# A change to a kernel

A Trainium2 kernel in raw Bass. Each change is traced through the code before it is run; then its result is given, and at the end why.

## The inputs

From the reference program:

~~~python
kernel_name = 'mk_seq_postln_d1_jaxref_r4_eec7fc'
_drawn_inputs = setup_inputs
def setup_inputs(seed: int=0):
    np.random.seed(seed)
    _w = jnp.asarray
    def _L0_attn_setup():
        import jax, jax.numpy as jnp
        import numpy as np
        B, T, C = (2, 512, 256)
        N_HEAD = 16
        HEAD_DIM = C // N_HEAD
        ATTN_MODE = 'local'
        LOCAL_ATTN_CTX = 64
        def build_mask(n, attn_mode, local_attn_ctx):
            i = jnp.arange(n)[:, None]
            j = jnp.arange(n)[None, :]
            causal = j <= i
            if attn_mode == 'all':
                return causal
            if attn_mode == 'local':
                return causal & (j >= i - local_attn_ctx)
            if attn_mode == 'strided':
                return causal & (j % local_attn_ctx == 0)
            raise ValueError(attn_mode)
        key = jax.random.key(seed)
        k1, k2, k3 = jax.random.split(key, 3)
        s = 0.02
        return {'x': jax.random.normal(k1, (B, T, C), dtype=jnp.float32), 'W_attn': jax.random.normal(k2, (C, 3 * C), dtype=jnp.float32) * s, 'b_attn': jnp.zeros((3 * C,), dtype=jnp.float32), 'W_proj': jax.random.normal(k3, (C, C), dtype=jnp.float32) * s, 'b_proj': jnp.zeros((C,), dtype=jnp.float32)}
    _L0_attn_in = _L0_attn_setup()
    def _L0_ffn_setup():
        import jax, jax.numpy as jnp
        import numpy as np
        LN_EPS = 1e-12
        key = jax.random.key(seed)
        ks = jax.random.split(key, 8)
        B, S, H, I, E = (4, 512, 256, 1024, 8)
        sH = 1.0 / np.sqrt(H)
        sI = 1.0 / np.sqrt(I)
        return {'hidden_states': jax.random.normal(ks[0], (B, S, H), dtype=jnp.float32), 'Wr': jax.random.uniform(ks[1], (E, H), jnp.float32, -sH, sH), 'W1': jax.random.uniform(ks[2], (E, H, I), jnp.float32, -sH, sH), 'b1': jax.random.uniform(ks[3], (E, I), jnp.float32, -sH, sH), 'Wo': jax.random.uniform(ks[4], (I, H), jnp.float32, -sI, sI), 'bo': jax.random.uniform(ks[5], (H,), jnp.float32, -sI, sI), 'gamma': jnp.ones((H,), jnp.float32), 'beta': jnp.zeros((H,), jnp.float32)}
    _L0_ffn_in = _L0_ffn_setup()
    _d = {'L0_attn_x': _L0_attn_in['x'], 'L0_attn_W_attn': _L0_attn_in['W_attn'], 'L0_attn_b_attn': _L0_attn_in['b_attn'], 'L0_attn_W_proj': _L0_attn_in['W_proj'], 'L0_attn_b_proj': _L0_attn_in['b_proj'], 'L0_ffn_Wr': _L0_ffn_in['Wr'], 'L0_ffn_W1': _L0_ffn_in['W1'], 'L0_ffn_b1': _L0_ffn_in['b1'], 'L0_ffn_Wo': _L0_ffn_in['Wo'], 'L0_ffn_bo': _L0_ffn_in['bo'], 'L0_ffn_gamma': _L0_ffn_in['gamma'], 'L0_ffn_beta': _L0_ffn_in['beta']}
    _x0 = _d['L0_attn_x']
    _d['L0_attn_x'] = jax.random.normal(jax.random.fold_in(jax.random.key(seed), 1), (2, 2048, 256), dtype=_x0.dtype)
    del _x0
    return _d
def setup_inputs(seed=0):
    import zlib
    import numpy as np
    out = dict(_drawn_inputs(seed))
    spreads = {'L0_attn_b_attn': (0.0, 0.1),
     'L0_attn_b_proj': (0.0, 0.1),
     'L0_ffn_gamma': (1.0, 0.2),
     'L0_ffn_beta': (0.0, 0.1)}
    factors = {'L0_attn_W_attn': 3.177, 'L0_ffn_b1': 8.0, 'L0_ffn_bo': 5.907}
    for name, (base, spread) in spreads.items():
        noise = np.random.default_rng([zlib.crc32(name.encode()), seed]).standard_normal(out[name].shape)
        drawn = base * np.exp(spread * noise) if base else spread * noise
        out[name] = jnp.asarray(drawn.astype(out[name].dtype))
    for name, factor in factors.items():
        out[name] = (out[name] * factor).astype(out[name].dtype)
    return out
~~~

## The kernel

This version passes the check below. Parts that the changes do not touch are left out, as marked.

~~~python
import concourse.bass as bass
from concourse import mybir
from contextlib import ExitStack
def attention_then_routed_ffn(
    nc: bass.Bass,
    x: bass.AP,
    w_attn: bass.AP,
    b_attn: bass.AP,
    w_proj: bass.AP,
    b_proj: bass.AP,
    w_router: bass.AP,
    w1: bass.AP,
# ... lines 13 to 18 left out
):
    f32, f16, bf16 = mybir.dt.float32, mybir.dt.float16, mybir.dt.bfloat16
    i32, u32 = mybir.dt.int32, mybir.dt.uint32
    ALU = mybir.AluOpType
    ACT = mybir.ActivationFunctionType
    AX = mybir.AxisListType
    P = 128
    B, T, C = x.shape
    E, _, I = w1.shape
    N = B * T
    HEADS = 16
    HD = C // HEADS
    BLK = 64
    SCALE = float(HD) ** -0.5
    TILES = N // P
    SEQ = T // P
    CC = C // P
    CH = HEADS // CC
    PAIRS = CH // 2
# ... lines 38 to 44 stand in the diff
    MASKED = -1e30
    ROW = C + 1
    NO_TOKEN = 1 << 20
    UNITS = E * CC
    assert UNITS * 2 == TILES and TILES % 2 == 0 and SLOT_TILES % 2 == 1
    x_rows = x.rearrange("b (t p) c -> (b t) p c", p=P)
# ... lines 51 to 57 stand in the diff
    ctx = ExitStack()
    with ctx:
        def sb(name, shape, dt):
            return ctx.enter_context(nc.sbuf_tensor(name, shape, dt))
        def sem(name):
            return ctx.enter_context(nc.semaphore(name))
# ... lines 64 to 67 left out
        wa = [sb(f"wa_{s}", [P, CC, 3 * C], f16) for s in ("hi", "lo")]
        wp = [sb(f"wp_{s}", [P, CC, C], f16) for s in ("hi", "lo")]
        wo = [sb(f"wo_{s}", [P, IC, C], f16) for s in ("hi", "lo")]
        w1s = [sb(f"w1_{s}", [P, UNITS, I], f16) for s in ("hi", "lo")]
# ... lines 72 to 83 left out
        ident = sb("ident", [P, P], f32)
# ... lines 85 to 88 left out
        before = sb("before", [P, P], bf16)
        ones_b = sb("ones_b", [P, P], bf16)
        fill = sb("fill", [P, ROW], f32)
        power, zero, eps_outer, eps_ffn = (sb(n, [P, 1], f32) for n in ("power", "zero", "eps_outer", "eps_ffn"))
        xin = [sb(f"xin{k}", [P, C], f32) for k in range(2)]
        xres = [sb(f"xres{k}", [P, C], f32) for k in range(2)]
        xT = [sb(f"xT_{s}", [P, CC, P], f16) for s in ("hi", "lo")]
# ... lines 96 to 102 left out
        probs = [sb(f"probs{u}", [P, PAIRS, P], f32) for u in range(UNITS_T)]
        rden = sb("rden", [P, CC, 2 * PAIRS], f32)
        att = sb("att", [P, 2, CC, PAIRS, HD], f32)
        attT = [sb(f"attT_{s}", [P, 2, 2, BLK], f16) for s in ("hi", "lo")]
        y = sb("y", [P, C], f32)
        stats = sb("stats", [P, 6], f32)
# ... lines 109 to 154 stand in the diff
        stats_a = sb("stats_a", [P, 6], f32)
# ... lines 156 to 160 left out
        rs_a = sb("rs_a", [P, 1], f32)
        rs_b = sb("rs_b", [P, 1], f32)
        ps = ctx.enter_context(nc.psum_tensor("ps", [P, 8, 512], f32))
# ... lines 164 to 169 stand in the diff
        ps_o = ps[:, 6:6 + CC, 0:2 * PAIRS * 2 * (HD + 1)].rearrange("p c (n o) -> p c n o", o=2 * (HD + 1))
        ps_h = [ps[:, 2 * k:2 * k + 2, :] for k in range(2)]
        ps_y = [ps[:, 4 + k, 0:C] for k in range(2)]
        ps_sx = [ps[:, 6 + k, 0:CC * P].rearrange("p (k t) -> p k t", k=CC) for k in range(2)]
# ... lines 174 to 180 stand in the diff
        setupT_done, setupT_out = sem("setupT_done"), sem("setupT_out")
        xT_done, xh_done, xl_done = sem("xT_done"), sem("xh_done"), sem("xl_done")
        qk_done, qkh_done, qkl_done = sem("qk_done"), sem("qkh_done"), sem("qkl_done")
        kcar_done = sem("kcar_done")
        v_done, v_out, vlow_done, vhigh_done = sem("v_done"), sem("v_out"), sem("vlow_done"), sem("vhigh_done")
        s_done, mx_done, diag_done, st_done = sem("s_done"), sem("mx_done"), sem("diag_done"), sem("st_done")
        exp_done, pv_done = sem("exp_done"), sem("pv_done")
        rden_done, att_done, attT_done = sem("rden_done"), sem("att_done"), sem("attT_done")
# ... lines 189 to 199 stand in the diff
        sT_done, sh_done, sl_done = sem("sT_done"), sem("sh_done"), sem("sl_done")
        h_done, g_done, hh_done, hl_done = sem("h_done"), sem("g_done"), sem("hh_done"), sem("hl_done")
        ffn_done, y2_done, bna_done, mva_done = sem("ffn_done"), sem("y2_done"), sem("bna_done"), sem("mva_done")
# ... lines 203 to 206 left out
        out_st = [sem(f"out_st{k}") for k in range(2)]
        ATTN_LOADS, FFN_LOADS = 6, 6
        N_CONSTS = 1
        def apart(eng):
            eng.wait_ge(attn_w_ld, 16 * ATTN_LOADS)
        def variant(t):
            if isinstance(t, int):
# ... lines 214 to 228 stand in the diff
            body(0, 0, 0, True, True, True, False)
            body(1, 1, 0, True, True, True, True)
# ... lines 231 to 234 left out
            last = SLOT_TILES - 1
# ... lines 236 to 240 left out
        def _(sp):
# ... lines 242 to 245 left out
            sp.dma_start(bv[:, :], b_attn[2 * C:3 * C].unsqueeze(0).broadcast_to([P, C])).then_inc(attn_w_ld, 16)
            for o in range(2):
                sp.dma_start(wp_in[:, o, :], w_proj.rearrange("(n o d) c -> o n d c", o=2, d=HD)[o])\
# ... lines 249 to 256 stand in the diff
                    sp.dma_start(xin[p][:, :], x_rows[t + 2]).then_inc(xin_ld[p], 16)
                wait(sp, y_done, t - 1)
                sp.dma_start(xres[p][:, :], x_rows[t]).then_inc(xres_ld[p], 16)
                if p == 0:
                    wait(sp, w1l_done, 2 * hf)
                    sp.dma_start(w1_in[:, :], w1_units[hf]).then_inc(w1_ld, 16)
            for t in range(3):
                body(t, t % 2, t // 2)
            with sp.Fori(0, (TILES - 6) // 2) as i:
                body(2 * i + 3, 1, i + 1)
# ... lines 267 to 288 stand in the diff
                loads(2 * i + 3, 1, i + 1)
# ... lines 290 to 295 left out
        def _(pool):
            step = [0]
            def link(ins):
                step[0] += 1
                ins.then_inc(consts_step, 1)
                pool.wait_ge(consts_step, step[0])
            link(nc.gpsimd.memset(ident[:, :], 0.0))
            link(nc.gpsimd.affine_select(out=ident[:, :], in_=ident[:, :], compare_op=ALU.not_equal, fill=1.0,
# ... lines 304 to 310 stand in the diff
            link(nc.gpsimd.affine_select(out=band[:, :], in_=band[:, :], compare_op=ALU.is_ge, fill=0.0,
                                         base=HD - 1, pattern=[[HD, CH]], channel_multiplier=-1))
# ... lines 313 to 315 left out
            for e in range(2):
                r = slice(BLK * e, BLK * e + BLK)
                for sign, base in ((1, 0), (-1, BLK)):
                    link(nc.gpsimd.affine_select(
                        out=mask_q[r, :, :], in_=mask_q[r, :, :], compare_op=ALU.is_ge, fill=MASKED,
                        base=base, pattern=[[0, 2], [sign, P]], channel_multiplier=-sign))
# ... lines 322 to 326 left out
            nc.gpsimd.memset(k_[0][:, :, :, 0:BLK], 0.0)
# ... lines 328 to 346 stand in the diff
                    nc.gpsimd.tensor_tensor(k_[1 - p][:, :, :, 0:BLK], k_[p][:, :, :, P:P + BLK],
                                            zero[:, :].unsqueeze(2).unsqueeze(3).broadcast_to([P, 2, CC, BLK]),
                                            ALU.add)\
                        .then_inc(kcar_done, 1)
                def diagonals(u):
                    pool.wait_ge(mx_done, 4 * t + u + 1)
                    wait(pool, st_done, 4 * t + u - 1)
                    nc.gpsimd.tensor_tensor(
                        diag[u % 2][:, :, :], ident_b[:, :].unsqueeze(1).broadcast_to([P, PAIRS, P]),
                        mx[u % 2][:, :].unsqueeze(2).broadcast_to([P, PAIRS, P]), ALU.mult).then_inc(diag_done, 1)
                if cur:
                    diagonals(0)
                if prv:
                    pool.wait_ge(xres_ld[1 - p], 16 * (hf + p))
                    nc.gpsimd.tensor_tensor(xres[1 - p][:, :], xres[1 - p][:, :], bp[:, :], ALU.add)\
                        .then_inc(xrb_done, 1)
                if cur:
                    diagonals(1)
                    diagonals(2)
                if prv:
                    pool.wait_ge(mv_done, t)
                    wait(pool, x1_done, t - 1)
                    nc.gpsimd.tensor_tensor(veps[:, :], meanvar[:, 1:2], eps_outer[:, :], ALU.add)\
                        .then_inc(veps_done, 1)
                    pool.wait_ge(veps_done, t)
# ... lines 372 to 390 stand in the diff
                    pool.wait_ge(mva_done, j)
# ... lines 392 to 403 left out
                if norm:
# ... lines 405 to 409 left out
                    nc.gpsimd.tensor_tensor(rs_b[:, :], ve_b[:, :], power[:, :], ALU.pow)\
                        .then_inc(rsb_done, 1)
# ... lines 412 to 421 stand in the diff
        @block.scalar
        def _(act):
# ... lines 424 to 433 left out
            nc.scalar.activation(wp[0][:, :, :], wp_in[:, :, :], ACT.Copy, scale=W_UP).then_inc(whi_done, 1)
            act.wait_ge(ffn_w_ld, 16 * FFN_LOADS)
            nc.scalar.activation(wo[0][:, :, :], wo_in[:, :, :], ACT.Copy, scale=W_UP).then_inc(whi_done, 1)
# ... lines 437 to 443 stand in the diff
                    nc.scalar.activation(xT[0][:, :, :], ps_x, ACT.Copy).then_inc(xh_done, 1)
                if prv:
# ... lines 446 to 479 left out
                if prv:
                    act.wait_ge(x1T_done, t)
# ... lines 482 to 488 stand in the diff
                    act.wait_ge(sT_done, j + 3)
                    wait(act, h_done, 2 * j + 2)
                    nc.scalar.activation(sT[p][0][:, :, :], ps_sx[p], ACT.Copy).then_inc(sh_done, 1)
# ... lines 492 to 510 left out
        def _(dve):
# ... lines 512 to 519 left out
            nc.vector.scalar_tensor_tensor(wp[1][:, :, :], wp_in[:, :, :], W_UP, wp[0][:, :, :],
                                           ALU.mult, ALU.subtract).then_inc(wlo_done, 1)
# ... lines 522 to 528 stand in the diff
                    nc.vector.tensor_reduce(mx[u % 2][:, :], ps_s[u % 2].rearrange("p (a k) -> p a k", k=P),
                                            AX.X, ALU.max).then_inc(mx_done, 1)
                def spread(s):
                    for n in range(CH):
                        last = nc.vector.tensor_scalar(
# ... lines 534 to 536 left out
                if prv:
# ... lines 538 to 545 left out
                    for e in range(2):
                        r, own = slice(BLK * e, BLK * e + BLK), e * (HD + 1)
                        for c in range(CC):
                            last = nc.vector.tensor_tensor(
                                att[r, :, c, :, :].rearrange("p b a d -> p b a d"),
                                ps_o[r, c, :, own:own + HD].rearrange("p (b a) d -> p b a d", b=2),
# ... lines 552 to 566 stand in the diff
                    nc.vector.tensor_tensor(attT[1][:, :, :, :], ps_aT, attT[0][:, :, :, :], ALU.subtract)\
                        .then_inc(al_done, 1)
# ... lines 569 to 584 left out
                if prv:
                    dve.wait_ge(proj_done, t)
                    dve.wait_ge(xrb_done, t)
# ... lines 588 to 595 stand in the diff
                    apart(dve)
# ... lines 597 to 611 stand in the diff
                    spread(1).then_inc(qbd_done, 1)
# ... lines 613 to 615 left out
                    wait(dve, vhigh_done, t)
                    nc.vector.scalar_tensor_tensor(
                        v_cur[1 - p][:, :, 0:HD], ps_m[:, 0:C].rearrange("p (h d) -> p h d", h=HEADS), W_DOWN,
                        bv[:, :].rearrange("p (h d) -> p h d", h=HEADS), ALU.mult, ALU.add).then_inc(v_out, 1)
            walk_tokens(dve, body)
# ... lines 621 to 664 stand in the diff
                    a, b = half * IC // 2, (half + 1) * IC // 2
# ... lines 666 to 704 left out
                    nc.vector.bn_aggr(mv_b[:, :], stats_b[:, :]).then_inc(mvb_done, 1)
# ... lines 706 to 711 stand in the diff
                                            ALU.subtract, ALU.mult).then_inc(fin_done, 1)
            walk_slots(dve, body3)
        @block.tensor
        def _(pe):
            mm = nc.tensor.matmul
            def product(dst, left, right, start=True, stop=True):
                terms = [(l, r) for k in range(len(left)) for l, r in
                         ((left[k][0], right[k][0]), (left[k][1], right[k][0]), (left[k][0], right[k][1]))]
                for n, (l, r) in enumerate(terms):
                    last = mm(dst, l, r, start=start and n == 0, stop=stop and n == len(terms) - 1)
# ... lines 722 to 724 left out
            for k in range(CC):
                nc.tensor.transpose(ps[:, 1, k * E:(k + 1) * E], wr_in[:, k * P:(k + 1) * P], ident[0:E, 0:E])
# ... lines 727 to 733 stand in the diff
# ... lines 734 to 762 left out
                def values(u):
# ... lines 764 to 769 left out
                    for a in range(PAIRS):
                        h0 = CH * c + 2 * a
                        last = mm(ps_o[:, c, b * PAIRS + a, :], probs[u][:, a, :],
# ... lines 773 to 775 left out
                if cur:
                    scores(0)
                if nxt:
                    pe.wait_ge(xin_ld[1 - p], 16 * (hf + p + 1))
                    wait(pe, x1T_out, t - 1)
                    for k in range(CC):
                        last = nc.tensor.transpose(ps_x[:, k, :], xin[1 - p][:, k * P:(k + 1) * P], ident[:, :])
                    last.then_inc(xT_done, 1)
                if cur:
                    scores_t(0)
                    scores(1)
                if prv:
                    pe.wait_ge(att_done, t)
                    wait(pe, lg_out, t - 1)
                    for b in range(2):
                        last = nc.tensor.transpose(ps_m[:, b * P:(b + 1) * P],
# ... lines 792 to 794 left out
                if nxt:
# ... lines 796 to 798 left out
                    for m in range(2 * CC):
                        cols = slice(m * P, (m + 1) * P)
                        mm(ps_qk[:, m, :], bqk[:, cols], ones16[:, :], start=True, stop=False)
                        last = product(ps_qk[:, m, :], [(wa[0][:, k, cols], wa[1][:, k, cols]) for k in range(CC)],
                                       [(xT[0][:, k, :], xT[1][:, k, :]) for k in range(CC)], start=False)
# ... lines 804 to 809 stand in the diff
                        pe.wait_ge(wlo_done, 4)
                    product(ps_m[:, 0:C], [tuple(attT[s][:, e, :, :].rearrange("p b q -> p (b q)") for s in range(2))
                                            for e in range(2)],
                            [(wp[0][:, e, :], wp[1][:, e, :]) for e in range(2)]).then_inc(proj_done, 1)
                if cur:
# ... lines 815 to 823 left out
# ... lines 824 to 829 stand in the diff
                if cur:
                    values(2)
                if prv:
# ... lines 833 to 839 stand in the diff
                if prv:
                    pe.wait_ge(x1T_out, t)
                    wait(pe, v_out, t + 2 if nxt else 0)
                    for k in range(CC):
# ... lines 844 to 853 stand in the diff
                    pe.wait_ge(xa_ld[p], 16 * (hf + 2))
                    wait(pe, sl_done, j + 1)
                    for k in range(CC):
                        last = nc.tensor.transpose(ps_sx[p][:, k, :], xa[p][:, k * P:(k + 1) * P], ident[:, :])
# ... lines 858 to 913 left out
~~~

## The check

Each version is built for the chip and then run in the instruction-level simulator with its race detector on. The run must end, and the outputs must be finite and agree with the reference within bounds. A version can fail by a data race, a semaphore race, a deadlock, NaN or inf, wrong values, a read of memory that it has not written, or a refusal by the build. The simulator fills memory that was never written with NaN and refuses most reads of bytes that still belong to an earlier tile.

## Change 1, to the kernel above

~~~diff
--- before.py
+++ after.py
@@ -38,7 +38,8 @@
     UNITS_T = CC * 2
     IC = I // P
     SLOT_TILES = TILES + E - 1
-    SLOTS = SLOT_TILES * P
+    REGION = N + P
+    SLOTS = E * REGION + (E - 1) * P
     W_UP = 64.0
     W_DOWN = 1.0 / W_UP
     EPS_OUTER, EPS_FFN = 1e-5, 1e-12
@@ -51,7 +52,6 @@
     out_rows = out.rearrange("b t c -> (b t) c")
     w1_units = w1.rearrange("e (k p) i -> (e k) p i", p=P)
     slots = nc.dram_tensor("slots", [SLOTS, ROW], f32, kind="Internal").ap()
-    slot_tiles = slots.rearrange("(j p) c -> j p c", p=P)
     def wait(eng, sem, count):
         if not isinstance(count, int) or count > 0:
             eng.wait_ge(sem, count)
@@ -109,46 +109,44 @@
         meanvar = sb("meanvar", [P, 2], f32)
         veps = sb("veps", [P, 1], f32)
         rstd = sb("rstd", [P, 1], f32)
-        x1 = sb("x1", [P, C], f32)
         x1T = sb("x1T", [P, CC, P], f32)
-        rows = sb("rows", [P, TILES, ROW], f32)
-        logits = sb("logits", [P, TILES, E], f32)
-        slab = [t[:, :, :].rearrange("p a q -> p (a q)")[:, n * TILES * E:(n + 1) * TILES * E]
-                for t in probs for n in range(2)]
+        row = [sb(f"row{k}", [P, ROW], f32) for k in range(2)]
+        two_tiles = sb("two_tiles", [P, 1], f32)
+        logits = [sb(f"logits{k}", [P, E], f32) for k in range(2)]
         desc = sb("desc", [P, E], f32)
-        top = sb("top", [P, TILES], f32)
-        hit = slab[0].rearrange("p (t e) -> p t e", e=E)
-        pick = slab[1].rearrange("p (t e) -> p t e", e=E)
-        first = sb("first", [P, TILES], f32)
-        onehot = sb("onehot", [P, TILES, E], bf16)
-        in_tile = slab[4].rearrange("p (e t) -> p e t", e=E)
-        ones_et = sb("ones_et", [P, E * TILES], f32)
-        upto = sb("upto", [P, E * TILES], f32)
-        ahead = slab[5].rearrange("p (e t) -> p e t", e=E)
-        total = sb("total", [P, E], f32)
-        thresholds = sb("thresholds", [P, E, TILES], f32)
-        over = slab[6].rearrange("p (e t) -> p e t", e=E)
-        ntiles = sb("ntiles", [P, E], f32)
-        tend = sb("tend", [P, E], f32)
-        tstart = sb("tstart", [P, E], f32)
-        shift = sb("shift", [P, E], f32)
-        place = slab[7].rearrange("p (e t) -> p e t", e=E)
-        place2 = slab[2].rearrange("p (t e) -> p t e", e=E)
-        place3 = slab[3].rearrange("p (t e) -> p t e", e=E)
-        slot_f = sb("slot_f", [P, TILES], f32)
-        slot_of = sb("slot_of", [P, TILES], i32)
-        tile_no = sb("tile_no", [1, SLOT_TILES, E - 1], f32)
-        past = sb("past", [1, SLOT_TILES, E - 1], f32)
+        top = sb("top", [P, 1], f32)
+        pick = sb("pick", [P, E], f32)
+        first = sb("first", [P, 1], f32)
+        onehot = sb("onehot", [P, E], bf16)
+        next_slot = sb("next_slot", [P, E], f32)
+        place = sb("place", [P, E], f32)
+        placed = sb("placed", [P, E], f32)
+        slot_f = sb("slot_f", [P, 1], f32)
+        slot_of = [sb(f"slot_of{k}", [P, 1], i32) for k in range(2)]
+        region_at = sb("region_at", [1, E], f32)
+        pad_at = sb("pad_at", [1, E], i32)
+        total = sb("total", [1, E], f32)
+        thresholds = sb("thresholds", [1, E, TILES], f32)
+        over = sb("over", [1, E, TILES], f32)
+        ntiles = sb("ntiles", [1, E], f32)
+        ones_e = sb("ones_e", [1, E], f32)
+        tend = sb("tend", [1, E], f32)
+        skip = sb("skip", [1, E], f32)
+        tile_no = sb("tile_no", [1, SLOT_TILES, E], f32)
+        past = sb("past", [1, SLOT_TILES, E], f32)
+        skipped = sb("skipped", [1, SLOT_TILES, E], f32)
+        offset = sb("offset", [1, SLOT_TILES], f32)
+        base_f = sb("base_f", [1, SLOT_TILES], f32)
+        base = sb("base", [1, SLOT_TILES], i32)
         expert_f = sb("expert_f", [1, SLOT_TILES], f32)
         expert = sb("expert", [1, SLOT_TILES], i32)
         xa = [sb(f"xa{k}", [P, C], f32) for k in range(2)]
         xr = [sb(f"xr{k}", [P, C], f32) for k in range(2)]
         token = [sb(f"token{k}", [P, 2], f32) for k in range(2)]
+        token_i = [sb(f"token_i{k}", [P, 1], i32) for k in range(2)]
         sT = [[sb(f"sT{k}_{s}", [P, CC, P], f16) for s in ("hi", "lo")] for k in range(2)]
-        free = rows[:, :, :].rearrange("p t c -> p (t c)")
-        g = [free[:, k * I:(k + 1) * I].rearrange("p (i t) -> p i t", i=IC) for k in range(2)]
-        h = [[free[:, 2 * I + n * (I // 2):2 * I + (n + 1) * (I // 2)].bitcast(f16)
-              .rearrange("p (i t) -> p i t", i=IC) for n in (2 * k, 2 * k + 1)] for k in range(2)]
+        g = [sb(f"g{k}", [P, IC, P], f32) for k in range(2)]
+        h = [[sb(f"h{k}_{s}", [P, IC, P], f16) for s in ("hi", "lo")] for k in range(2)]
         room = [qbd[k][:, :, :, :, :, :].rearrange("p s c b h q -> p (s c b h q)").bitcast(f32) for k in range(2)]
         xbo, xbe, fin = ([room[k][:, n * C:(n + 1) * C] for k in range(2)] for n in range(3))
         y2, ng, z = (room[n % 2][:, (3 + n // 2) * C:(4 + n // 2) * C] for n in range(3))
@@ -164,6 +162,7 @@
         ps_x = ps[:, 0, 0:CC * P].rearrange("p (k t) -> p k t", k=CC)
         ps_qk = ps[:, 0, :].rearrange("p (m t) -> p m t", m=2 * CC)
         ps_m = ps[:, 1, :]
+        ps_rank = ps_m[:, C:C + 2 * E]
         ps_aT = ps_m[:, 0:C].rearrange("p (b e q) -> p e b q", b=2, e=2)
         ps_s = [ps[:, 2 + k, :] for k in range(2)]
         ps_t = [ps[:, 4 + k, :] for k in range(2)]
@@ -174,7 +173,8 @@
         attn_w_ld, ffn_w_ld = sem("attn_w_ld"), sem("ffn_w_ld")
         xin_ld = [sem(f"xin_ld{k}") for k in range(2)]
         xres_ld = [sem(f"xres_ld{k}") for k in range(2)]
-        w1_ld, fill_st, disp_st = sem("w1_ld"), sem("fill_st"), sem("disp_st")
+        w1_ld, fill_st, pad_st = sem("w1_ld"), sem("fill_st"), sem("pad_st")
+        disp_st = [sem(f"disp_st{k}") for k in range(2)]
         consts_done, consts_step = sem("consts_done"), sem("consts_step")
         qbd_done = sem("qbd_done")
         whi_done, wlo_done = sem("whi_done"), sem("wlo_done")
@@ -189,11 +189,14 @@
         ah_done, al_done = sem("ah_done"), sem("al_done")
         proj_done, xrb_done, y_done = sem("proj_done"), sem("xrb_done"), sem("y_done")
         bn_done, mv_done, rstd_done = sem("bn_done"), sem("mv_done"), sem("rstd_done")
-        x1_done, row_done, x1T_done, x1T_out = sem("x1_done"), sem("row_done"), sem("x1T_done"), sem("x1T_out")
+        x1_done, number_done, x1T_done, x1T_out = sem("x1_done"), sem("number_done"), sem("x1T_done"), sem("x1T_out")
         lg_done, lg_out = sem("lg_done"), sem("lg_out")
         w1h_done, w1l_done = sem("w1h_done"), sem("w1l_done")
-        route_step, onehot_done, rank_done = sem("route_step"), sem("onehot_done"), sem("rank_done")
-        slots_known = sem("slots_known")
+        top_done, pick_done, first_done, onehot_done = sem("top_done"), sem("pick_done"), sem("first_done"), sem("onehot_done")
+        rank_done, place_done, next_done, placed_done = sem("rank_done"), sem("place_done"), sem("next_done"), sem("placed_done")
+        slotf_done, slot_done, pads_known = sem("slotf_done"), sem("slot_done"), sem("pads_known")
+        table_step, bases_known, slots_known = sem("table_step"), sem("bases_known"), sem("slots_known")
+        number_out = sem("number_out")
         xa_ld = [sem(f"xa_ld{k}") for k in range(2)]
         xr_ld = [sem(f"xr_ld{k}") for k in range(2)]
         token_ld = [sem(f"token_ld{k}") for k in range(2)]
@@ -214,15 +217,17 @@
                 return min(t % SEQ, 1)
             return (t % SEQ + (SEQ - 1)) // SEQ
         def walk_tokens(eng, body):
-            body(-1, 1, -1, True, False, False)
-            body(0, 0, 0, True, True, False)
-            body(1, 1, 0, True, True, True)
-            body(2, 0, 1, True, True, True)
-            with eng.Fori(0, (TILES - 4) // 2) as i:
-                body(2 * i + 3, 1, i + 1, True, True, True)
-                body(2 * i + 4, 0, i + 2, True, True, True)
-            body(TILES - 1, 1, (TILES - 1) // 2, False, True, True)
-            body(TILES, 0, TILES // 2, False, False, True)
+            body(-1, 1, -1, True, False, False, False)
+            body(0, 0, 0, True, True, False, False)
+            body(1, 1, 0, True, True, True, False)
+            for t in range(2, 5):
+                body(t, t % 2, t // 2, True, True, True, True)
+            with eng.Fori(0, (TILES - 6) // 2) as i:
+                body(2 * i + 5, 1, i + 2, True, True, True, True)
+                body(2 * i + 6, 0, i + 3, True, True, True, True)
+            body(TILES - 1, 1, (TILES - 1) // 2, False, True, True, True)
+            body(TILES, 0, TILES // 2, False, False, True, True)
+            body(TILES + 1, 1, TILES // 2, False, False, False, True)
         def walk_slots(eng, body):
             body(-2, 0, -1, True, False, False, False)
             body(-1, 1, -1, True, True, False, False)
@@ -249,8 +254,8 @@
                     .then_inc(attn_w_ld, 16)
             sp.dma_start(bp[:, :], b_proj.unsqueeze(0).broadcast_to([P, C])).then_inc(attn_w_ld, 16)
             sp.wait_ge(consts_done, N_CONSTS)
-            sp.dma_start(slot_tiles.rearrange("j p c -> p j c"),
-                         fill[:, :].unsqueeze(1).broadcast_to([P, SLOT_TILES, ROW])).then_inc(fill_st, 16)
+            sp.dma_start(slots[E * REGION:SLOTS, :].rearrange("(j p) c -> p j c", p=P),
+                         fill[:, :].unsqueeze(1).broadcast_to([P, E - 1, ROW])).then_inc(fill_st, 16)
             def body(t, p, hf):
                 if not isinstance(t, int) or t + 2 < TILES:
                     wait(sp, xT_done, t + 1)
@@ -267,22 +272,35 @@
                 body(2 * i + 4, 0, i + 2)
             for t in range(TILES - 3, TILES):
                 body(t, t % 2, t // 2)
+            sp.wait_ge(pads_known, 1)
+            for e in range(E):
+                at = sp.value_load(pad_at[0:1, e:e + 1], min_val=0, max_val=SLOTS - P)
+                sp.dma_start(slots[bass.ds(at, P), :], fill[:, :]).then_inc(pad_st, 16)
+            sp.wait_ge(bases_known, 1)
+            def rows_of(j, first, last):
+                at = sp.value_load(base[0:1, bass.ds(j, 1)], min_val=0, max_val=SLOTS - P)
+                return slots[bass.ds(at, P), first:last]
             sp.wait_ge(fill_st, 16)
-            sp.wait_ge(disp_st, 16 * TILES)
-            sp.dma_start(xa[0][:, :], slot_tiles[0][:, 0:C]).then_inc(xa_ld[0], 16)
-            sp.dma_start(xa[1][:, :], slot_tiles[1][:, 0:C]).then_inc(xa_ld[1], 16)
-            sp.dma_start(xr[0][:, :], slot_tiles[0][:, 0:C]).then_inc(xr_ld[0], 16)
+            sp.wait_ge(pad_st, 16 * E)
+            for k in range(2):
+                sp.wait_ge(disp_st[k], 16 * TILES // 2)
+            sp.dma_start(xa[0][:, :], rows_of(0, 0, C)).then_inc(xa_ld[0], 16)
+            sp.dma_start(xa[1][:, :], rows_of(1, 0, C)).then_inc(xa_ld[1], 16)
+            sp.dma_start(xr[0][:, :], rows_of(0, 0, C)).then_inc(xr_ld[0], 16)
             sp.wait_ge(sT_done, 1)
-            sp.dma_start(xa[0][:, :], slot_tiles[2][:, 0:C]).then_inc(xa_ld[0], 16)
+            sp.dma_start(xa[0][:, :], rows_of(2, 0, C)).then_inc(xa_ld[0], 16)
             def loads(j, p, hf):
                 if not isinstance(j, int) or j + 3 < SLOT_TILES:
+                    src = rows_of(j + 3, 0, C)
                     sp.wait_ge(sT_done, j + 2)
-                    sp.dma_start(xa[1 - p][:, :], slot_tiles[j + 3][:, 0:C]).then_inc(xa_ld[1 - p], 16)
+                    sp.dma_start(xa[1 - p][:, :], src).then_inc(xa_ld[1 - p], 16)
                 if not isinstance(j, int) or j + 1 < SLOT_TILES:
+                    src = rows_of(j + 1, 0, C)
                     wait(sp, xbe_done, j)
-                    sp.dma_start(xr[1 - p][:, :], slot_tiles[j + 1][:, 0:C]).then_inc(xr_ld[1 - p], 16)
-                wait(sp, out_st[p], 16 * hf)
-                sp.dma_start(token[p][:, :], slot_tiles[j][:, C - 1:ROW]).then_inc(token_ld[p], 16)
+                    sp.dma_start(xr[1 - p][:, :], src).then_inc(xr_ld[1 - p], 16)
+                src = rows_of(j, C - 1, ROW)
+                wait(sp, number_out, j - 1)
+                sp.dma_start(token[p][:, :], src).then_inc(token_ld[p], 16)
             for j in range(3):
                 loads(j, j % 2, j // 2)
             with sp.Fori(0, (SLOT_TILES - 7) // 2) as i:
@@ -304,7 +322,7 @@
                                          base=0, pattern=[[-1, P]], channel_multiplier=1))
             link(nc.gpsimd.tensor_copy(ident_b[:, :], ident[:, :]))
             link(nc.gpsimd.memset(fill[:, :], 0.0))
-            link(nc.gpsimd.memset(fill[:, C:ROW].bitcast(i32), NO_TOKEN))
+            link(nc.gpsimd.memset(fill[:, C:ROW], float(NO_TOKEN)))
             link(nc.gpsimd.memset(band[:, :], 1.0))
             link(nc.gpsimd.affine_select(out=band[:, :], in_=band[:, :], compare_op=ALU.is_ge, fill=0.0,
                                          base=0, pattern=[[-HD, CH]], channel_multiplier=1))
@@ -328,19 +346,23 @@
             link(nc.gpsimd.memset(ones_b[:, :], 1.0))
             link(nc.gpsimd.affine_select(out=before[:, :], in_=ones_b[:, :], compare_op=ALU.is_ge, fill=0.0,
                                          base=-1, pattern=[[1, P]], channel_multiplier=-1))
-            nc.gpsimd.iota(rows[:, :, C:ROW].bitcast(i32), pattern=[[P, TILES], [0, 1]], base=0,
-                           channel_multiplier=1)
+            for k in range(2):
+                nc.gpsimd.iota(row[k][:, C:ROW], pattern=[[0, 1]], base=k * P, channel_multiplier=1,
+                               allow_small_or_imprecise_dtypes=True)
+            for start in (next_slot[:, :], region_at[:, :]):
+                nc.gpsimd.iota(start, pattern=[[REGION, E]], base=0, channel_multiplier=0,
+                               allow_small_or_imprecise_dtypes=True)
             nc.gpsimd.iota(desc[:, :], pattern=[[-1, E]], base=E, channel_multiplier=0,
                            allow_small_or_imprecise_dtypes=True)
-            nc.gpsimd.memset(ones_et[:, :], 1.0)
-            for const, value in ((power, -0.5), (zero, 0.0), (eps_outer, EPS_OUTER), (eps_ffn, EPS_FFN)):
+            nc.gpsimd.memset(ones_e[:, :], 1.0)
+            for const, value in ((two_tiles, 2.0 * P), (power, -0.5), (zero, 0.0), (eps_outer, EPS_OUTER), (eps_ffn, EPS_FFN)):
                 nc.gpsimd.memset(const[:, :], value)
             nc.gpsimd.iota(thresholds[:, :, :], pattern=[[0, E], [P, TILES]], base=0, channel_multiplier=0,
                            allow_small_or_imprecise_dtypes=True)
-            nc.gpsimd.iota(tile_no[:, :, :], pattern=[[1, SLOT_TILES], [0, E - 1]], base=0,
+            nc.gpsimd.iota(tile_no[:, :, :], pattern=[[1, SLOT_TILES], [0, E]], base=0,
                            channel_multiplier=0, allow_small_or_imprecise_dtypes=True).then_inc(consts_done, 1)
             pool.wait_ge(attn_w_ld, 16 * ATTN_LOADS)
-            def body(t, p, hf, nxt, cur, prv):
+            def body(t, p, hf, nxt, cur, prv, old):
                 if cur:
                     pool.wait_ge(qkl_done, t + 1)
                     wait(pool, st_done, 4 * t)
@@ -372,19 +394,22 @@
                     nc.gpsimd.tensor_tensor(rstd[:, :], veps[:, :], power[:, :], ALU.pow).then_inc(rstd_done, 1)
                 if cur:
                     diagonals(3)
-                if prv:
+                if prv and not (isinstance(t, int) and t < 3):
+                    wait(pool, disp_st[1 - p], 16 * (hf + p - 1))
+                    wait(pool, number_done, t - 3)
+                    nc.gpsimd.tensor_tensor(row[1 - p][:, C:ROW], row[1 - p][:, C:ROW], two_tiles[:, :], ALU.add)\
+                        .then_inc(number_done, 1)
+                if old:
+                    if not prv:
+                        pool.wait_ge(number_done, t - 3)
                     apart(pool)
-                    pool.wait_ge(x1_done, t)
-                    nc.gpsimd.tensor_copy(rows[:, t - 1, 0:C], x1[:, :]).then_inc(row_done, 1)
+                    pool.wait_ge(slot_done, t - 1)
+                    pool.wait_ge(x1_done, t - 1)
+                    nc.gpsimd.indirect_dma_start(
+                        out=slots, out_offset=bass.IndirectOffsetOnAxis(ap=slot_of[p][:, :], axis=0),
+                        in_=row[p][:, :], in_offset=None, bounds_check=SLOTS - 1, oob_is_err=False)\
+                        .then_inc(disp_st[p], 16)
             walk_tokens(pool, body)
-            pool.wait_ge(row_done, TILES)
-            pool.wait_ge(fill_st, 16)
-            pool.wait_ge(slots_known, 1)
-            for t in range(TILES):
-                nc.gpsimd.indirect_dma_start(
-                    out=slots, out_offset=bass.IndirectOffsetOnAxis(ap=slot_of[:, t:t + 1], axis=0),
-                    in_=rows[:, t, :], in_offset=None, bounds_check=SLOTS - 1, oob_is_err=False)\
-                    .then_inc(disp_st, 16)
             pool.wait_ge(ffn_w_ld, 16 * FFN_LOADS)
             def body3(j, p, hf, load, up, down, norm):
                 if norm:
@@ -412,10 +437,10 @@
                 if norm:
                     apart(pool)
                     pool.wait_ge(fin_done, j)
-                    pool.wait_ge(token_ld[1 - p], 16 * (hf + p))
+                    pool.wait_ge(number_out, j)
                     nc.gpsimd.indirect_dma_start(
                         out=out_rows,
-                        out_offset=bass.IndirectOffsetOnAxis(ap=token[1 - p][:, 1:2].bitcast(i32), axis=0),
+                        out_offset=bass.IndirectOffsetOnAxis(ap=token_i[1 - p][:, :], axis=0),
                         in_=fin[1 - p], in_offset=None, bounds_check=N - 1, oob_is_err=False)\
                         .then_inc(out_st[1 - p], 16)
             walk_slots(pool, body3)
@@ -437,7 +462,7 @@
             act.wait_ge(setupT_done, 1)
             nc.scalar.activation(wrT[:, :, :], ps[:, 1, 0:CC * E].rearrange("p (k e) -> p k e", k=CC), ACT.Copy)
             nc.scalar.activation(b1T[:, :], ps[:, 1, P:P + E * IC], ACT.Copy).then_inc(setupT_out, 1)
-            def body(t, p, hf, nxt, cur, prv):
+            def body(t, p, hf, nxt, cur, prv, old):
                 if nxt:
                     act.wait_ge(xT_done, t + 2)
                     wait(act, v_done, t + 1)
@@ -482,7 +507,8 @@
                     wait(act, lg_done, t - 1)
                     nc.scalar.activation(x1T[:, :, :], ps_x, ACT.Copy).then_inc(x1T_out, 1)
                     act.wait_ge(lg_done, t)
-                    nc.scalar.activation(logits[:, t - 1, :], ps_m[:, 0:E], ACT.Copy).then_inc(lg_out, 1)
+                    wait(act, onehot_done, t - 2)
+                    nc.scalar.activation(logits[1 - p][:, :], ps_m[:, 0:E], ACT.Copy).then_inc(lg_out, 1)
             walk_tokens(act, body)
             def body3(j, p, hf, load, up, down, norm):
                 if load:
@@ -522,7 +548,7 @@
             dve.wait_ge(whi_done, 4)
             nc.vector.scalar_tensor_tensor(wo[1][:, :, :], wo_in[:, :, :], W_UP, wo[0][:, :, :],
                                            ALU.mult, ALU.subtract).then_inc(wlo_done, 1)
-            def body(t, p, hf, nxt, cur, prv):
+            def body(t, p, hf, nxt, cur, prv, old):
                 def maxima(u):
                     dve.wait_ge(s_done, 4 * t + u + 1)
                     wait(dve, diag_done, 4 * t + u - 1)
@@ -552,15 +578,30 @@
                                 rden[r, c, :].rearrange("p (b a) -> p b a", b=2).unsqueeze(3)
                                 .broadcast_to([BLK, 2, PAIRS, HD]), ALU.mult)
                     last.then_inc(att_done, 1)
+                if old:
+                    dve.wait_ge(lg_out, t - 1)
+                    nc.vector.tensor_reduce(top[:, :], logits[p][:, :], AX.X, ALU.max).then_inc(top_done, 1)
                 if cur:
                     maxima(0)
+                if old:
+                    dve.wait_ge(top_done, t - 1)
+                    nc.vector.scalar_tensor_tensor(pick[:, :], logits[p][:, :], top[:, :], desc[:, :],
+                                                   ALU.is_equal, ALU.mult).then_inc(pick_done, 1)
                 if nxt:
                     dve.wait_ge(xh_done, t + 2)
                     wait(dve, v_done, t + 1)
                     nc.vector.tensor_tensor(xT[1][:, :, :], ps_x, xT[0][:, :, :], ALU.subtract)\
                         .then_inc(xl_done, 1)
+                if old:
+                    dve.wait_ge(pick_done, t - 1)
+                    nc.vector.tensor_reduce(first[:, :], pick[:, :], AX.X, ALU.max).then_inc(first_done, 1)
                 if cur:
                     maxima(1)
+                if old:
+                    dve.wait_ge(first_done, t - 1)
+                    wait(dve, rank_done, t - 2)
+                    nc.vector.tensor_scalar(onehot[:, :], desc[:, :], first[:, :], None, ALU.is_equal)\
+                        .then_inc(onehot_done, 1)
                 if prv:
                     dve.wait_ge(ah_done, t)
                     wait(dve, proj_done, t - 1)
@@ -588,8 +629,19 @@
                     wait(dve, x1_done, t - 1)
                     nc.vector.scalar_tensor_tensor(y[:, :], ps_m[:, 0:C], W_DOWN, xres[1 - p][:, :],
                                                    ALU.mult, ALU.add).then_inc(y_done, 1)
+                if old:
+                    dve.wait_ge(rank_done, t - 1)
+                    wait(dve, next_done, t - 2)
+                    nc.vector.tensor_tensor(place[:, :], ps_rank[:, 0:E], next_slot[:, :], ALU.add)\
+                        .then_inc(place_done, 1)
+                    nc.vector.tensor_tensor(next_slot[:, :], ps_rank[:, E:2 * E], next_slot[:, :], ALU.add)\
+                        .then_inc(next_done, 1)
                 if cur:
                     maxima(2)
+                if old:
+                    dve.wait_ge(place_done, t - 1)
+                    dve.wait_ge(onehot_done, t - 1)
+                    nc.vector.tensor_tensor(placed[:, :], place[:, :], onehot[:, :], ALU.mult).then_inc(placed_done, 1)
                 if prv:
                     dve.wait_ge(y_done, t)
                     nc.vector.bn_stats(stats[:, :], y[:, :]).then_inc(bn_done, 1)
@@ -597,15 +649,23 @@
                     dve.wait_ge(bn_done, t)
                     wait(dve, rstd_done, t - 1)
                     nc.vector.bn_aggr(meanvar[:, :], stats[:, :]).then_inc(mv_done, 1)
+                if old:
+                    dve.wait_ge(placed_done, t - 1)
+                    nc.vector.tensor_reduce(slot_f[:, :], placed[:, :], AX.X, ALU.add).then_inc(slotf_done, 1)
                 if cur:
                     maxima(3)
+                if old:
+                    apart(dve)
+                    dve.wait_ge(slotf_done, t - 1)
+                    wait(dve, disp_st[p], 16 * (hf - 1))
+                    nc.vector.tensor_copy(slot_of[p][:, :], slot_f[:, :]).then_inc(slot_done, 1)
                 if nxt:
                     spread(0)
                 if prv:
                     dve.wait_ge(rstd_done, t)
-                    wait(dve, x1T_done, t - 1)
-                    wait(dve, row_done, t - 1)
-                    nc.vector.tensor_scalar(x1[:, :], y[:, :], meanvar[:, 0:1], rstd[:, :],
+                    wait(dve, x1T_done, t - 2)
+                    wait(dve, disp_st[1 - p], 16 * (hf + p - 1))
+                    nc.vector.tensor_scalar(row[1 - p][:, 0:C], y[:, :], meanvar[:, 0:1], rstd[:, :],
                                             ALU.subtract, ALU.mult).then_inc(x1_done, 1)
                 if nxt:
                     dve.wait_ge(qkl_done, t + 2)
@@ -621,44 +681,25 @@
             step = [0]
             def link(ins):
                 step[0] += 1
-                ins.then_inc(route_step, 1)
-                dve.wait_ge(route_step, step[0])
-            lg = logits[:, :, :]
-            over_e = lambda a: a.unsqueeze(2).broadcast_to([P, TILES, E])
-            per_e = desc[:, :].unsqueeze(1).broadcast_to([P, TILES, E])
-            dve.wait_ge(lg_out, TILES)
-            link(nc.vector.tensor_reduce(top[:, :], lg, AX.X, ALU.max))
-            link(nc.vector.tensor_tensor(hit[:, :, :], lg, over_e(top[:, :]), ALU.is_equal))
-            link(nc.vector.tensor_tensor(pick[:, :, :], hit[:, :, :], per_e, ALU.mult))
-            link(nc.vector.tensor_reduce(first[:, :], pick[:, :, :], AX.X, ALU.max))
-            nc.vector.tensor_tensor(onehot[:, :, :], per_e, over_e(first[:, :]), ALU.is_equal)\
-                .then_inc(onehot_done, 1)
-            dve.wait_ge(rank_done, 1)
-            tot_ps = ps[:, 1, 0:TILES * E].rearrange("p (t e) -> p e t", e=E)
-            link(nc.vector.tensor_copy(in_tile[:, :, :], tot_ps))
-            link(nc.vector.tensor_tensor_scan(upto[:, :], ones_et[:, :], in_tile[:, :, :].rearrange("p e t -> p (e t)"),
-                                              0.0, ALU.mult, ALU.add))
-            link(nc.vector.tensor_tensor(ahead[:, :, :], upto[:, :].rearrange("p (e t) -> p e t", e=E),
-                                         in_tile[:, :, :], ALU.subtract))
-            link(nc.vector.tensor_reduce(total[:, :], in_tile[:, :, :], AX.X, ALU.add))
-            link(nc.vector.tensor_tensor(over[:, :, :], total[:, :].unsqueeze(2).broadcast_to([P, E, TILES]),
+                ins.then_inc(table_step, 1)
+                dve.wait_ge(table_step, step[0])
+            dve.wait_ge(next_done, TILES)
+            nc.vector.tensor_copy(pad_at[:, :], next_slot[0:1, :]).then_inc(pads_known, 1)
+            link(nc.vector.tensor_tensor(total[:, :], next_slot[0:1, :], region_at[:, :], ALU.subtract))
+            link(nc.vector.tensor_tensor(over[:, :, :], total[:, :].unsqueeze(2).broadcast_to([1, E, TILES]),
                                          thresholds[:, :, :], ALU.is_gt))
             link(nc.vector.tensor_reduce(ntiles[:, :], over[:, :, :], AX.X, ALU.add))
-            link(nc.vector.tensor_tensor_scan(tend[:, :], ones_et[:, 0:E], ntiles[:, :], 0.0, ALU.mult, ALU.add))
-            link(nc.vector.tensor_tensor(tstart[:, :], tend[:, :], ntiles[:, :], ALU.subtract))
-            link(nc.vector.scalar_tensor_tensor(shift[:, :], tstart[:, :], float(P), ahead[:, :, 0],
-                                                ALU.mult, ALU.subtract))
-            link(nc.vector.tensor_tensor(place[:, :, :], ahead[:, :, :],
-                                         shift[:, :].unsqueeze(2).broadcast_to([P, E, TILES]), ALU.add))
-            link(nc.vector.tensor_tensor(place2[:, :, :], ps[:, 0, 0:TILES * E].rearrange("p (t e) -> p t e", e=E),
-                                         place[:, :, :].rearrange("p e t -> p t e"), ALU.add))
-            link(nc.vector.tensor_tensor(place3[:, :, :], place2[:, :, :], onehot[:, :, :], ALU.mult))
-            link(nc.vector.tensor_reduce(slot_f[:, :], place3[:, :, :], AX.X, ALU.add))
-            link(nc.vector.tensor_copy(slot_of[:, :], slot_f[:, :]))
+            nc.vector.tensor_scalar(skip[:, :], ntiles[:, :], -float(P), float(REGION), ALU.mult, ALU.add)
+            link(nc.vector.tensor_tensor_scan(tend[:, :], ones_e[:, :], ntiles[:, :], 0.0, ALU.mult, ALU.add))
             link(nc.vector.tensor_tensor(past[:, :, :], tile_no[:, :, :],
-                                         tend[0:1, 0:E - 1].unsqueeze(1).broadcast_to([1, SLOT_TILES, E - 1]),
-                                         ALU.is_ge))
-            link(nc.vector.tensor_reduce(expert_f[:, :], past[:, :, :], AX.X, ALU.add))
+                                         tend[:, :].unsqueeze(1).broadcast_to([1, SLOT_TILES, E]), ALU.is_ge))
+            link(nc.vector.tensor_tensor(skipped[:, :, :], past[:, :, :],
+                                         skip[:, :].unsqueeze(1).broadcast_to([1, SLOT_TILES, E]), ALU.mult))
+            link(nc.vector.tensor_reduce(offset[:, :], skipped[:, :, :], AX.X, ALU.add))
+            link(nc.vector.scalar_tensor_tensor(base_f[:, :], tile_no[:, :, 0], float(P), offset[:, :],
+                                                ALU.mult, ALU.add))
+            nc.vector.tensor_copy(base[:, :], base_f[:, :]).then_inc(bases_known, 1)
+            link(nc.vector.tensor_reduce(expert_f[:, :], past[:, :, 0:E - 1], AX.X, ALU.add))
             nc.vector.tensor_copy(expert[:, :], expert_f[:, :]).then_inc(slots_known, 1)
             def body3(j, p, hf, load, up, down, norm):
                 def split(j, buf, half):
@@ -706,6 +747,11 @@
                 if up:
                     split(j + 1, 1 - p, 0)
                 if norm:
+                    apart(dve)
+                    dve.wait_ge(token_ld[1 - p], 16 * (hf + p))
+                    wait(dve, out_st[1 - p], 16 * (hf + p - 1))
+                    nc.vector.tensor_copy(token_i[1 - p][:, :], token[1 - p][:, 1:2]).then_inc(number_out, 1)
+                if norm:
                     dve.wait_ge(rsb_done, j)
                     wait(dve, out_st[1 - p], 16 * (hf + p - 1))
                     nc.vector.tensor_scalar(fin[1 - p], z, mv_b[:, 0:1], rs_b[:, :],
@@ -727,7 +773,7 @@
             nc.tensor.transpose(ps[:, 1, P:P + E * IC], b1_in[:, :], ident[0:E * IC, 0:E * IC])\
                 .then_inc(setupT_done, 1)
             pe.wait_ge(setupT_out, 1)
-            def body(t, p, hf, nxt, cur, prv):
+            def body(t, p, hf, nxt, cur, prv, old):
                 var = variant(t) if cur else 0
                 def mask(b):
                     return mask_q[:, bass.ds(var, 1), :].rearrange("p a k -> p (a k)") if b == 0 else mask_q[:, 1, :]
@@ -804,6 +850,14 @@
                     last.then_inc(qk_done, 1)
                 if cur:
                     less_maxima(0)
+                if old:
+                    pe.wait_ge(onehot_done, t - 1)
+                    if prv:
+                        pe.wait_ge(al_done, t)
+                    else:
+                        pe.wait_ge(lg_out, t - 1)
+                    mm(ps_rank[:, 0:E], before[:, :], onehot[:, :], start=True, stop=True)
+                    mm(ps_rank[:, E:2 * E], ones_b[:, :], onehot[:, :], start=True, stop=True).then_inc(rank_done, 1)
                 if prv:
                     pe.wait_ge(al_done, t)
                     if isinstance(t, int):
@@ -824,6 +878,7 @@
                     less_maxima(3)
                 if nxt:
                     wait(pe, y_done, t)
+                    wait(pe, next_done, t - 1)
                     product(ps_m[:, 0:C], [(xT[0][:, k, :], xT[1][:, k, :]) for k in range(CC)],
                             [(wa[0][:, k, 2 * C:3 * C], wa[1][:, k, 2 * C:3 * C]) for k in range(CC)])\
                         .then_inc(v_done, 1)
@@ -833,7 +888,7 @@
                     pe.wait_ge(x1_done, t)
                     wait(pe, qkl_done, t + 2 if nxt else 0)
                     for k in range(CC):
-                        last = nc.tensor.transpose(ps_x[:, k, :], x1[:, k * P:(k + 1) * P], ident[:, :])
+                        last = nc.tensor.transpose(ps_x[:, k, :], row[1 - p][:, k * P:(k + 1) * P], ident[:, :])
                     last.then_inc(x1T_done, 1)
                 if cur:
                     values(3)
@@ -844,10 +899,6 @@
                         last = mm(ps_m[:, 0:E], x1T[:, k, :], wrT[:, k, :], start=k == 0, stop=k == CC - 1)
                     last.then_inc(lg_done, 1)
             walk_tokens(pe, body)
-            pe.wait_ge(onehot_done, 1)
-            oh = onehot[:, :, :].rearrange("p t e -> p (t e)")
-            mm(ps[:, 0, 0:TILES * E], before[:, :], oh, start=True, stop=True)
-            mm(ps[:, 1, 0:TILES * E], ones_b[:, :], oh, start=True, stop=True).then_inc(rank_done, 1)
             TURNS = 17
             def body3(j, p, hf, load, up, down, norm):
                 if load:
~~~

### Trace

1. Hunks, in order.
- `SLOTS = 8*4224 + 7*128 = 34688`, one DRAM region per expert; `slot_tiles` goes.
- SBUF: `x1`, `rows` and the slabs go. New are `row[0..1]`, per-tile routing tiles, `g`, `h`, `token_i`.
- `ps_rank = ps_m[:, 256:272]`, bank 1.
- New semaphores; `disp_st` split by parity.
- `walk_tokens` gains `old` and a trip t=33 (TILES=32).
- SP: fills only the tail, pads regions, loads through `rows_of`; token load waits `number_out`.
- Pool: float token column, iotas, `number_done` add, scatter inside the loop, output offsets from `token_i`.
- ACT: `logits[1-p]`.
- DVE: per-tile routing chain, LayerNorm into `row[1-p]`, table code, `token_i` copy.
- PE: two rank matmuls, a `next_done` wait, transposes from `row`.

2. Walk shape. Trips -1..4 are static. `Fori` runs 13 times over t=5..30, with i=0 giving (5, p=1, hf=2) and (6, 0, 3). Then come 31, 32, 33. `old` holds for t=2..33, tile t-2, 32 tiles. The `old` semaphores reach t-1 at trip t and 32 at the end, matching `next_done >= TILES`. `disp_st[p]` gets 16 scatters each, 256 = `16 * TILES // 2`.

3. Space. `rows` freed 32*257*4 = 32896 bytes. Added: `g` 8192, `h` 8192, `row` 2056, `skipped` 1248; `past` grows to 1248. The total shrinks.

4. Does `row` get overwritten under a scatter? Tile s is written at trip s+1 and scattered at trip s+2. At t=3 (p=1, hf=1) DVE writes `row[0]` after `disp_st[0] >= 16`, tile 0's scatter from trip 2. At t=4 it waits `disp_st[1] >= 16`, from trip 3. At t=32 it waits `disp_st[1] >= 240`, the 15 scatters of tiles 1..29. Can a later increment fill a count? The next scatter on that parity needs `x1_done` from this very write, so no. PE's read of the old row is covered by `x1T_done >= t-2`.

5. Token column. Pool adds 256 to `row[1-p][:, C]` at trips 3..32, so `number_done` equals t-2 after trip t. Is the scatter at trip t ordered after the add of trip t-1? In trips 3..32 `wait(pool, number_done, t - 3)` precedes it and names that add; t=3 needs none, since tile 1 carries the iota value. At t=33, `number_done >= 30` is the trip-32 add. Iotas precede `consts_done` on Pool; DVE's wait on it is in left-out lines. Values stay below 2^24, exact in fp32.

6. `slot_of[p]` at trip t waits `disp_st[p] >= 16*(hf-1)`: t=4 gives 16 (trip 2), t=5 gives 16 (trip 3), t=33 gives 240. Pool reads it after `slot_done >= t-1`.

7. DVE chain reads after writes: `top_done`, `pick_done`, `first_done`, `place_done`, `placed_done`, `slotf_done` are each waited at t-1. Rewrites: `top` at trip t follows `first_done` of trip t-1, which came after `pick_done`. `place` follows `placed_done`/`slotf_done` waits. `slot_f` is rewritten after the copy of trip t-1; `dve.wait_ge(rank_done, t-1)` lies between, and ACT/PE chains pass through later DVE work such as `x1_done`. ACT rewrites `logits[1-p]` after `onehot_done >= t-2`, which follows both reads of that parity.

8. `next_slot`: `place` reads it, and the next DVE instruction writes it with no wait between. Is this unordered? It is a write after a read on one engine. The Trainium skill, "PSUM — Partial Sum Buffer", gives VectorE a strict FIFO queue, and its "VectorE: DVE Perf Modes" warns only of read after write. Both instructions stream the same eight elements in queue order. How the detector treats this pair the Trainium skill does not say; it stays a moderate risk. The read of the next trip is closed by `next_done >= t-2`.

9. Bank 1, PE's rank write at trip t. Earlier readers: ACT's logits copy, closed through `onehot_done` after `lg_out >= t-1`; `ps_aT` readers, closed by `al_done >= t`, which itself follows `ah_done`; the `v_out` read of trip t-1, closed since the logits matmul waited `v_out`. DVE's rank reads of trip t-1 precede `onehot_done` in the chain `place_done`, and `next_done` precedes `placed_done` in queue order.

10. Bank 1, DVE's rank reads. PE issues rank, then proj into columns 0:256. DVE reads `ps_rank` after `rank_done` and after `proj_done >= t` in the `y` block just above, so proj is finished. The v product waits `y_done >= t` and `next_done >= t-1`. For t=31, 32 (no `nxt`) the next bank-1 write is the logits matmul, after `x1T_out`, `x1T_done`, `x1_done`, which DVE signals after `place_done` was waited and after the `next_slot` instruction in its queue. At t=33 only rank writes. Later `ps_h[0]` covers bank 1; its waits are left out, though `slots_known` and the `xa` loads follow `next_done >= 32`. Proj's `start=True` clears bits, not data, so the rank values survive.

11. Cycle? PE waits `onehot_done` before proj; DVE emits it after `maxima(1)`, needing `scores(1)`, which PE issues earlier. PE waits `next_done` before v; DVE emits it after `y_done`, before `maxima(2)`. DVE's waits on `disp_st` name scatters of trips t-1 and t-2; Pool's trip t-1 scatter needs `slot_done` t-2 and `x1_done` t-2, both earlier. No loop closes.

12. DRAM. Padding writes rows `next_slot..+127`; scatters write below `next_slot`, so they are disjoint, and the spare 128 rows keep pads inside the region. All loads follow `fill_st`, `pad_st >= 128` and both `disp_st`. Base for tile j is 128j plus the sum of (4224 - 128·ntiles) over finished experts, the right offset in a region. For j past all experts it is 33792 + 128(j - total), with total at least 32 and j at most 38, so at most 34560 = `SLOTS - P`, inside the fill. Every row read was written.

13. Table chain. `skip` has no increment of its own; two `link` waits on later DVE instructions come before its read. `pad_at`, `base` are read by SP after `pads_known`, `bases_known`.

14. Tokens. At trip j, tile j-1: DVE waits `token_ld[1-p] >= 16*(hf+p)` (j=1: 16) and `out_st` of tile j-3, then sets `number_out` to j. SP loads tile j after `number_out >= j-1`, the copy of tile j-2 in the same buffer. Pool waits `number_out >= j`. Padded rows give 2^20, dropped by `bounds_check`.

15. Weighing. No fault is certain. The riskiest new access is DVE reading `ps_rank` in the shared bank 1, closed by `proj_done >= t` and `wait(pe, next_done, t - 1)`. Left over are the same-engine rewrite of `next_slot` and register use by the many `value_load` calls. The forecast is a pass.

Verdict before the run: it passes the check (chance of passing: 66 in 100).

### Result

The version passed the check.

## Why change 1 passed

A near version failed with a data race:

~~~text
PsumBankConflict: PSUM bank conflict (core 0): DVE READ(ps) and the earlier PE WRITE(ps) both use PSUM bank 0, partitions 0-31, and nothing orders them: the earlier instruction is PE instruction #335 and engine DVE is only synchronized with PE instructions through #333.
Prior Instruction I-3740 :  PE Matmult out=[dt.float32@ps_set+128:[[4096, 128], [1, 128]]] in=[dt.float32@ident_set:[[128, 128], [1, 128]], dt.float32@row1_set+128:[[257, 128], [1, 128]]] start_tensor_calc=True stop_tensor_calc=True is_transpose=True tile_size=(128, 128) tile_position=(0, 0)  update:S[x1T_done]++1
[cut]
~~~

From that version to this one (the hunks that bear on the fault; 4 others are left out):

~~~diff
--- before.py
+++ after.py
@@ -161,7 +161,7 @@
         ps = ctx.enter_context(nc.psum_tensor("ps", [P, 8, 512], f32))
         ps_x = ps[:, 0, 0:CC * P].rearrange("p (k t) -> p k t", k=CC)
-        ps_rank = ps[:, 0, CC * P:CC * P + 2 * E]
         ps_qk = ps[:, 0, :].rearrange("p (m t) -> p m t", m=2 * CC)
         ps_m = ps[:, 1, :]
+        ps_rank = ps_m[:, C:C + 2 * E]
         ps_aT = ps_m[:, 0:C].rearrange("p (b e q) -> p e b q", b=2, e=2)
         ps_s = [ps[:, 2 + k, :] for k in range(2)]
@@ -625,6 +630,17 @@
                     nc.vector.scalar_tensor_tensor(y[:, :], ps_m[:, 0:C], W_DOWN, xres[1 - p][:, :],
                                                    ALU.mult, ALU.add).then_inc(y_done, 1)
+                if old:
+                    dve.wait_ge(rank_done, t - 1)
+                    wait(dve, next_done, t - 2)
+                    nc.vector.tensor_tensor(place[:, :], ps_rank[:, 0:E], next_slot[:, :], ALU.add)\
+                        .then_inc(place_done, 1)
+                    nc.vector.tensor_tensor(next_slot[:, :], ps_rank[:, E:2 * E], next_slot[:, :], ALU.add)\
+                        .then_inc(next_done, 1)
                 if cur:
                     maxima(2)
+                if old:
+                    dve.wait_ge(place_done, t - 1)
+                    dve.wait_ge(onehot_done, t - 1)
+                    nc.vector.tensor_tensor(placed[:, :], place[:, :], onehot[:, :], ALU.mult).then_inc(placed_done, 1)
                 if prv:
                     dve.wait_ge(y_done, t)
@@ -654,20 +678,4 @@
                         v_cur[1 - p][:, :, 0:HD], ps_m[:, 0:C].rearrange("p (h d) -> p h d", h=HEADS), W_DOWN,
                         bv[:, :].rearrange("p (h d) -> p h d", h=HEADS), ALU.mult, ALU.add).then_inc(v_out, 1)
-                if old:
-                    dve.wait_ge(rank_done, t - 1)
-                    wait(dve, next_done, t - 2)
-                    nc.vector.tensor_tensor(place[:, :], ps_rank[:, 0:E], next_slot[:, :], ALU.add)\
-                        .then_inc(place_done, 1)
-                    nc.vector.tensor_tensor(next_slot[:, :], ps_rank[:, E:2 * E], next_slot[:, :], ALU.add)\
-                        .then_inc(next_done, 1)
-                    dve.wait_ge(place_done, t - 1)
-                    dve.wait_ge(onehot_done, t - 1)
-                    nc.vector.tensor_tensor(placed[:, :], place[:, :], onehot[:, :], ALU.mult).then_inc(placed_done, 1)
-                    dve.wait_ge(placed_done, t - 1)
-                    nc.vector.tensor_reduce(slot_f[:, :], placed[:, :], AX.X, ALU.add).then_inc(slotf_done, 1)
-                    apart(dve)
-                    dve.wait_ge(slotf_done, t - 1)
-                    wait(dve, disp_st[p], 16 * (hf - 1))
-                    nc.vector.tensor_copy(slot_of[p][:, :], slot_f[:, :]).then_inc(slot_done, 1)
             walk_tokens(dve, body)
             step = [0]
@@ -844,4 +851,12 @@
                 if cur:
                     less_maxima(0)
+                if old:
+                    pe.wait_ge(onehot_done, t - 1)
+                    if prv:
+                        pe.wait_ge(al_done, t)
+                    else:
+                        pe.wait_ge(lg_out, t - 1)
+                    mm(ps_rank[:, 0:E], before[:, :], onehot[:, :], start=True, stop=True)
+                    mm(ps_rank[:, E:2 * E], ones_b[:, :], onehot[:, :], start=True, stop=True).then_inc(rank_done, 1)
                 if prv:
                     pe.wait_ge(al_done, t)
@@ -864,4 +879,5 @@
                 if nxt:
                     wait(pe, y_done, t)
+                    wait(pe, next_done, t - 1)
                     product(ps_m[:, 0:C], [(xT[0][:, k, :], xT[1][:, k, :]) for k in range(CC)],
                             [(wa[0][:, k, 2 * C:3 * C], wa[1][:, k, 2 * C:3 * C]) for k in range(CC)])\
@@ -869,12 +885,4 @@
                 if cur:
                     values(2)
-                if old:
-                    pe.wait_ge(onehot_done, t - 1)
-                    wait(pe, qkl_done, t + 2 if nxt else 0)
-                    if not nxt:
-                        pe.wait_ge(x1T_out, t - 1)
-                        pe.wait_ge(next_done, t - 2)
-                    mm(ps_rank[:, 0:E], before[:, :], onehot[:, :], start=True, stop=True)
-                    mm(ps_rank[:, E:2 * E], ones_b[:, :], onehot[:, :], start=True, stop=True).then_inc(rank_done, 1)
                 if prv:
                     pe.wait_ge(x1_done, t)
~~~

The new `ps_rank` shares a PSUM bank with other PE outputs. The Trainium skill, "PSUM — Partial Sum Buffer", states that two engines collide on one bank × quadrant even at disjoint columns, and the message applies the same rule.

The near version had `ps_rank = ps[:, 0, CC * P:CC * P + 2 * E]`, in bank 0 beside `ps_x`. PE issued the rank matmuls directly before the two `row[1 - p]` transposes. DVE read the ranks after `dve.wait_ge(rank_done, t - 1)`, which does not cover those transposes. The message names #335 (I-3740), the second transpose of `row1`, and says DVE is synchronized only through #333, likely the matmul raising `rank_done`. The read is likely the `place` instruction; the message is cut before it.

Here the ranks sit in bank 1, columns 256:272, and DVE's read is fenced on both sides:
- PE writes rank, then proj. DVE reads after the `y` block's `dve.wait_ge(proj_done, t)`, so proj is finished.
- The next bank-1 write, the v product, waits `wait(pe, next_done, t - 1)`, raised by the last rank read.
- In trips 31 and 32 the next write is the logits matmul, reached through the later `x1_done`.

The rank write itself waits `al_done` (or `lg_out` at t=33). Removing only the `next_done` wait was not run.

The trace in hindsight. Step 10 decided it, with step 9: it closed the `ps_rank` read with `proj_done >= t` and `next_done >= t-1`; step 15 named the shared bank as the main risk.

Parts rested on left-out lines: step 5 (DVE's wait on `consts_done`), step 9 (ACT's `ps_aT` read behind `ah_done`) and step 10 (the waits before `ps_h[0]`).

The pass settles two doubts for the check. The detector accepts the unwaited rewrite of `next_slot` after `place` reads it (step 8), and the build accepts the `value_load` calls (step 15). Neither was run on a chip.

To carry over. When a small matmul output is placed in spare columns of a PSUM bank already in use, list every PE write to that bank. Check that each new read by another engine waits for the PE write before it and is waited for by the PE write after it; disjoint columns give no protection.
